# A change to a kernel

A Trainium2 kernel in raw Bass. Each change is traced through the code before it is run; then its result is given, and at the end why.

## The inputs

From the reference program:

~~~python
kernel_name = 'mk_flamingo_gated_d1_seqx_r4_7e32c1'
~~~

The reference program's inputs, by name, type and shape:

~~~text
x: float32 [8, 256, 512]
ctx_2048: float32 [8, 256, 512]
mask_BxSx4224_bf0: bool [8, 256, 1056]
g_xattn: float32 [1]
g_ffn: float32 [1]
L0_xattn_wq: float32 [512, 512]
L0_xattn_wk: float32 [512, 512]
L0_xattn_wv: float32 [512, 512]
L0_xattn_wo: float32 [512, 512]
L0_ffn_gate_w: float32 [64, 512]
L0_ffn_mask_up_w: float32 [8, 512, 8]
L0_ffn_gate_proj_w: float32 [8, 352, 512]
L0_ffn_up_proj_w: float32 [8, 352, 512]
L0_ffn_down_proj_w: float32 [8, 512, 352]
L0_ffn_inv_map: int32 [8, 8]
~~~

## The kernel

This version passes the check below. Parts that the changes do not touch are left out, as marked.

~~~python
from contextlib import ExitStack
import concourse.bass as bass
from concourse import mybir
ALU = mybir.AluOpType
ACT = mybir.ActivationFunctionType
AX = mybir.AxisListType
F32 = mybir.dt.float32
F32R = mybir.dt.float32r
I32 = mybir.dt.int32
P = 128
B, S, D = 8, 256, 512
DT = D // P
ST = S // P
NT = B * ST
N = B * S
KEYS = 2 * S
KT = KEYS // P
BANK = 512
E, G, GS, INNER = 64, 8, 8, 352
# ... lines 20 to 25 left out
QUADS = 2 * UNITS
# ... lines 27 to 32 left out
GROUP_A, GROUP_B, GROUP_C = slice(0, 3), slice(3, 6), slice(6, 8)
# ... lines 34 to 48 left out
def f32(ap):
    return ap.bitcast(F32)
# ... lines 51 to 55 left out
def accumulate(nc, out, pairs):
    for n, (stationary, moving) in enumerate(pairs):
        last = nc.tensor.matmul(out, stationary, moving, start=n == 0, stop=n == len(pairs) - 1)
# ... lines 59 to 61 left out
        self.engine, self.semaphore, self.per_turn = engine, semaphore, per_turn
    def begin(self, turn):
        self.before, self.n = turn * self.per_turn, 0
# ... lines 65 to 72 left out
        self.first = b == 0
        self.second = b == 1
        self.next = b is None or b + 1 < B
        self.back = b is None or b >= 1
        self.route = b is None or b >= 2
# ... lines 78 to 86 left out
def layer_program(nc, x, ctx_nat, ctx_t, w_qkvo, w_gate_up, w_down, mask_up, gate_t, inv_map, gains, out):
    with ExitStack() as stack:
# ... lines 89 to 151 left out
        sums_raw, sums_lo, sums_hi = [], [], []
# ... lines 153 to 168 left out
        kt_hi = a("kt_hi", [P, DT, KEYS], F32R)
        kt_lo = a("kt_lo", [P, DT, KEYS], F32R)
        at_context = a.at
        ctxt_raw = a("ctxt_raw", [P, DT, S], F32)
        ctx_raw = a("ctx_raw", [P, ST, D], F32)
        at_values = a.at
        v_hi = a("v_hi", [P, KT, D], F32R)
        v_lo = a("v_lo", [P, KT, D], F32R)
# ... lines 177 to 182 left out
        pt_lo = a("pt_lo", [P, KT, S], F32R)
        at_probs = a.at
        probs = a("probs", [P, ST, KEYS], F32)
        x2_raw = nc.alloc_sbuf_tensor_at("x2_raw", [P, DT, S], F32, offset=at_probs)
        at_ot = a.at
        ot_hi = a("ot_hi", [P, DT, S], F32R)
        ot_lo = a("ot_lo", [P, DT, S], F32R)
        w_raw = nc.alloc_sbuf_tensor_at("w_raw", [P, 2, DT, D], F32, offset=at_pt)
        x2r_hi = nc.alloc_sbuf_tensor_at("x2r_hi", [P, DT, S], F32R, offset=at_pt)
        x2r_lo = nc.alloc_sbuf_tensor_at("x2r_lo", [P, DT, S], F32R, offset=at_pt + width([P, DT, S]))
# ... lines 193 to 201 left out
        def piece_home(i):
            return i % 2 if i < PIECES else 2
# ... lines 204 to 248 left out
        bank = [stack.enter_context(nc.psum_tensor(f"bank{i}", [P, BANK], F32)) for i in range(8)]
# ... lines 250 to 272 left out
        s_kc_hi, s_kc_lo, s_vc_hi, s_vc_lo = map(sem, ("kc_hi", "kc_lo", "vc_hi", "vc_lo"))
# ... lines 274 to 276 left out
        s_x2, s_x2_hi, s_x2_lo, s_x2_raw = map(sem, ("x2_ready", "x2_hi_done", "x2_lo_done", "x2_raw_done"))
        s_x2_out, s_x2_raw_out, s_scal_out, s_soft_out = map(
# ... lines 279 to 288 left out
        s_piece_sum, s_piece_hi, s_piece_lo, s_piece_out = map(
            sem, ("piece_sums", "piece_hi", "piece_lo", "piece_stored"))
# ... lines 291 to 319 left out
        quads = [Quad(q) for q in range(QUADS)]
        block = stack.enter_context(nc.Block())
        @block.sync
        def _(sp):
# ... lines 324 to 332 left out
            sp.dma_start(ctxt_raw[:], ctx_t[0]).then_inc(s_ctxt_in, 16)
            sp.dma_start(ctx_raw[:], ctx_tiles[0]).then_inc(s_ctx_in, 16)
# ... lines 335 to 338 left out
            def store_x2(r, hi, lo):
                tokens = slice(r * S, (r + 1) * S)
                sp.wait_ge(s_x2_lo, 2 * r + 2)
                sp.dma_start(x2h_dram[:, :, tokens], f32(hi[:])).then_inc(s_x2_out, 16)
                sp.dma_start(x2l_dram[:, :, tokens], f32(lo[:])).then_inc(s_x2_out, 16)
                sp.wait_ge(s_x2_raw, r + 1)
                sp.dma_start(x2_dram[:, :, tokens], x2_raw[:]).then_inc(s_x2_raw_out, 16)
            def store_scalars(r):
                sp.wait_ge(s_scal, r + 1)
                sp.dma_start(scal_rows[r], scal_out[:].rearrange("p t j g -> p (t j g)"),
                             allow_slow_non_contiguous=True).then_inc(s_scal_out, 16)
            def store_soft(r):
                sp.wait_ge(s_st_sb, r + 1)
                sp.dma_start(soft_dram[:, :, r * S:(r + 1) * S], f32(soft_out[:])).then_inc(s_soft_out, 16)
# ... lines 353 to 359 left out
            def load_piece(i):
                first, second, _ = piece_tokens(i)
# ... lines 362 to 365 left out
                sp.wait_ge(s_x2_raw_out, 16 * (second // S + 1))
                for n, at in enumerate((first, second)):
                    sp.dma_start(sums_raw[piece_home(i)][:, n], x2_dram[:, :, at:at + PIECE]).then_inc(s_piece_in[piece_home(i)], 16)
            def store_piece(i):
                _, _, at = piece_tokens(i)
                sp.wait_ge(s_piece_lo, i + 1)
                for dram, part in ((th_dram, sums_hi), (tl_dram, sums_lo)):
                    sp.dma_start(dram[:, :, :, at:at + PIECE].rearrange("p t k n -> p (t k) n"),
                                 f32(part[piece_home(i)][:]).rearrange("p c k n -> p (c k) n")).then_inc(s_piece_out, 16)
            def load_block(s, order):
                which = ORDER[order]
                into = tokens_at(s, order)
                for part, (x2p_dram, tp_dram) in enumerate(((x2h_dram, th_dram), (x2l_dram, tl_dram))):
# ... lines 379 to 385 left out
            for b in range(B):
                if b == B - 1:
                    sp.wait_ge(s_piece_out, 32 * PIECES)
                    load_weights(quads[0])
# ... lines 390 to 392 left out
                if b >= 2:
                    store_x2(b - 2, ot_hi, ot_lo)
                if b >= 3:
                    store_scalars(b - 3)
                if b + 1 < B:
                    sp.wait_ge(s_kc_lo, b + 1)
                    sp.dma_start(ctxt_raw[:], ctx_t[b + 1]).then_inc(s_ctxt_in, 16)
# ... lines 400 to 405 left out
                if b + 1 < B:
                    sp.wait_ge(s_vc_lo, b + 1)
                    sp.dma_start(ctx_raw[:], ctx_tiles[b + 1]).then_inc(s_ctx_in, 16)
# ... lines 409 to 424 left out
            sp.wait_ge(s_kc_lo, B)
            sp.wait_ge(s_vc_lo, B)
            load_weights(quads[1])
# ... lines 428 to 432 left out
            load_weights(quads[2])
# ... lines 434 to 438 left out
            sp.wait_ge(s_scal_out, 16 * (B - 3))
            for j in range(2):
                load_scalars(0, j)
            for quad in quads:
                q, u, j = quad.q, quad.u, quad.j
                if 1 <= q < QUADS - 2:
                    sp.wait_ge(s_fw_lo, 3 * q + 3)
                    load_weights(quads[q + 2])
                if q + 1 < QUADS and not quads[q + 1].first_pass:
                    after = quads[q + 1]
                    sp.wait_ge(s_m3, q)
                    sp.dma_start(f32(a_stack[:, after.j]).rearrange("p m r -> p (m r)"),
                                 a_dram[2 * after.p + after.j]).then_inc(s_a_in[after.j], 16)
# ... lines 452 to 457 left out
                if q == 0:
                    store_x2(B - 2, x2r_hi, x2r_lo)
                if q == 2:
                    store_x2(B - 1, x2r_hi, x2r_lo)
# ... lines 462 to 472 left out
                if q == 21:
                    for order, read in enumerate((s_m1, s_m6)):
# ... lines 475 to 485 left out
                if q == 20:
                    sp.wait_ge(s_soft_out, 16 * B)
                    sp.wait_ge(s_scal_out, 16 * B)
# ... lines 489 to 491 left out
                if q == 21:
                    sp.wait_ge(s_m3, q)
                    load_soft(1, 0)
                    for order, read in enumerate((s_m2, s_p5, s_m7, s_m4)):
# ... lines 496 to 503 left out
                if q in (24, 25):
                    tiles = slice(4 * (q - 24), 4 * (q - 23))
                    sp.wait_ge(s_res, PAIRS * UNIT_TILES - UNIT_TILES + tiles.stop)
                    sp.dma_start(out_tiles[:, tiles, :], xres[:, tiles, :]).then_inc(s_out, 16)
            stores = [slice(UNIT_TILES, UNIT_TILES + 4)] + [slice(t, t + 1) for t in range(UNIT_TILES + 4, NT)]
# ... lines 509 to 513 left out
        def _(pool):
# ... lines 515 to 518 left out
                           base=0, channel_multiplier=0).then_inc(s_const, 1)
            pool.wait_ge(s_const, 1)
            nc.gpsimd.affine_select(out=ident[:], in_=ident[:], compare_op=ALU.not_equal, fill=1.0, base=0,
# ... lines 522 to 535 stand in the diff
            context_lo(1)
            pool.wait_ge(s_mu_hi, 3)
            nc.gpsimd.tensor_tensor(mu[:, :, :, A_REST], mu_raw[:], f32(mu[:, :, :, A_HI]), ALU.subtract).then_inc(s_mu_lo, 1)
            def weight_sums(quad):
                raw = raw_of(quad)
                pool.wait_ge(s_w_in[quad.q % 2], 16 * (quad.q // 2 + 1))
                nc.gpsimd.tensor_tensor(raw[:, W_S1], raw[:, W_U0], raw[:, W_U1], ALU.add).then_inc(s_sums, 1)
                nc.gpsimd.tensor_tensor(raw[:, W_S3], raw[:, W_G0], raw[:, W_U0], ALU.subtract).then_inc(s_sums, 1)
                pool.wait_ge(s_sums, 4 * quad.q + 1)
                nc.gpsimd.tensor_tensor(raw[:, W_S2], raw[:, W_S1], raw[:, W_G0], ALU.subtract).then_inc(s_sums, 1)
                pool.wait_ge(s_sums, 4 * quad.q + 3)
                nc.gpsimd.tensor_tensor(raw[:, W_S4], raw[:, W_G1], raw[:, W_S2], ALU.subtract).then_inc(s_sums, 1)
            def weight_low(quad, n, group):
                pool.wait_ge(s_fw_hi, 3 * quad.q + n + 1)
                nc.gpsimd.tensor_tensor(wgu_lo[:, group], raw_of(quad)[:, group], f32(wgu_hi[:, group]),
                                        ALU.subtract).then_inc(s_fw_lo, 1)
            def piece_sums(i):
                raw = sums_raw[piece_home(i)]
                chunk_0, chunk_1 = raw[:, 0], raw[:, 1]
                low, high = slice(0, 2), slice(2, 4)
                pool.wait_ge(s_piece_in[piece_home(i)], 32 * (i // 2 + 1 if i < PIECES else i - PIECES + 1))
                nc.gpsimd.tensor_tensor(chunk_0[:, low], chunk_1[:, low], chunk_0[:, low],
                                        ALU.subtract).then_inc(s_piece_sum, 1)
                pool.wait_ge(s_piece_sum, 4 * i + 1)
                nc.gpsimd.tensor_tensor(chunk_1[:, low], chunk_1[:, high], chunk_1[:, low],
                                        ALU.subtract).then_inc(s_piece_sum, 1)
                pool.wait_ge(s_piece_sum, 4 * i + 2)
                nc.gpsimd.tensor_tensor(chunk_1[:, high], chunk_1[:, high], chunk_0[:, low],
                                        ALU.subtract).then_inc(s_piece_sum, 1)
                pool.wait_ge(s_piece_sum, 4 * i + 3)
                nc.gpsimd.tensor_tensor(chunk_0[:, high], chunk_0[:, high], chunk_1[:, high],
# ... lines 567 to 584 stand in the diff
                pool.wait_ge(s_wd_hi, 2 * u + j + 1)
                hi, lo = wd_of(u)
                nc.gpsimd.tensor_tensor(lo[:, j], wd_raw[:, j], f32(hi[:, j]), ALU.subtract).then_inc(s_wd_lo, 1)
            def act_low(quad, c):
                hi, lo = at_block(quad.u, quad.j, c)
                pool.wait_ge(s_at_hi, 2 * quad.q + c + 1)
                nc.gpsimd.tensor_tensor(lo, tmp[quad.set][:, SUM_3 if c else ACTED], f32(hi),
                                        ALU.subtract).then_inc(s_at_lo, 1)
            weight_sums(quads[1])
            for quad in quads:
                q = quad.q
                if quad.j == 0 and quad.u >= 2:
                    for j in range(2):
                        wd_low(quad.u - 1, j)
# ... lines 599 to 607 stand in the diff
                    if q == 2:
# ... lines 609 to 616 stand in the diff
                    if q < 3:
                        weight_sums(quads[q + 2])
                    if q in (11, 13, 15, 17):
                        piece_sums(PIECES + (q - 11) // 2)
            for j in range(2):
                wd_low(UNITS - 1, j)
            act_low(quads[-1], 0)
            act_low(quads[-1], 1)
        @block.scalar
        def _(eng):
# ... lines 627 to 632 left out
            def weight_hi(m, j):
                eng.wait_ge(s_win[m][j], 16)
                nc.scalar.copy(half_of(w_hi(m), j), half_of(w_raw_of(m), j)).then_inc(s_w_hi, 1)
            def hi_of(ready, done, value, dst, src):
                eng.wait_ge(ready, value)
                nc.scalar.copy(dst, src).then_inc(done, 1)
            def norm_hi(b):
                for j in range(2):
                    hi_of(s_xnt, s_xnt_hi, 2 * b + j + 1, xnt_hi[:, 2 * j:2 * j + 2, :], bank[2 + j][:])
# ... lines 642 to 650 stand in the diff
            def token_exp(r):
                eng.wait_ge(s_centre, r + 1)
                nc.scalar.activation(prob[:], prob[:], ACT.Exp).then_inc(s_exp_tok, 1)
            def weights_copy(r, at=6):
                eng.wait_ge(s_wet, r + 1)
                nc.scalar.copy(we_t[:], bank[at][0:E, 0:S]).then_inc(s_wet_sb, 1)
# ... lines 657 to 659 left out
            def soft_copies(r):
                soft_half = soft.rearrange("p t (h e) -> p (t h) e", h=2)
                eng.wait_ge(s_soft, r + 1)
                nc.scalar.copy(stack_tok[:].rearrange("p t h (k e) -> p (t h) k e", e=HALF_E)[:, :, 0:3, :],
                               soft_half.unsqueeze(2).broadcast_to([P, 2 * ST, 3, HALF_E])).then_inc(s_soft_hi, 1)
            def soft_t_copy(r):
                eng.wait_ge(s_st, r + 1)
                nc.scalar.copy(soft_out[:], bank[7][:].rearrange("p (h n) -> p h n", h=2)).then_inc(s_st_sb, 1)
            def group_a(quad):
                return GROUP_A if quad.first_pass else GROUP_A_LATER
            def weight_high(quad, n, group):
                eng.wait_ge(s_sums, 4 * quad.q + 4)
                nc.scalar.copy(wgu_hi[:, group], raw_of(quad)[:, group]).then_inc(s_fw_hi, 1)
            def piece_high(i):
                eng.wait_ge(s_piece_sum, 4 * i + 4)
                nc.scalar.copy(sums_hi[piece_home(i)][:], sums_raw[piece_home(i)][:]).then_inc(s_piece_hi, 1)
            def iteration(b, part):
                r = b - 2
                for j in range(2):
                    hi_of(s_q, s_q_hi, 2 * b + j + 1, qt_hi[:, 2 * j:2 * j + 2, :], bank[j][:])
                if part.first:
                    for j in range(2):
# ... lines 682 to 697 stand in the diff
                    soft_exp(b - 3)
                    soft_copies(b - 3)
                if part.route:
                    logits_copy(r)
                if part.route:
                    out_hi(b - 1, stored=b - 1)
# ... lines 704 to 707 left out
                eng.wait_ge(s_ctx_in, 16 * (b + 1))
                nc.scalar.copy(v_hi[:, 0:ST, :], ctx_raw[:]).then_inc(s_vc_hi, 1)
                if part.route:
# ... lines 711 to 716 stand in the diff
                if part.route:
                    eng.wait_ge(s_x2_raw_out, 16 * (b - 1))
                for t in range(ST):
                    eng.wait_ge(s_bias, 2 * b + t + 1)
                    nc.scalar.activation(probs[:, t, :], bank[t][:], ACT.Exp, bias=exp_bias[:, t:t + 1],
                                         scale=SCALE, accum_out=row_sum[:, t:t + 1]).then_inc(s_exp, 1)
                    if part.first and t == 0:
# ... lines 724 to 733 stand in the diff
                    hi_of(s_pt, s_pt_hi, 2 * b + j + 1, pt_hi[:, 2 * j:2 * j + 2, :], bank[6 + j][:])
            for j in range(2):
# ... lines 736 to 741 left out
            nc.scalar.copy(gate_w[:, :, 0, :], gate_raw[:]).then_inc(s_gate_hi, 1)
            for b in range(B):
                iteration(b, Parts(b))
                if b == 1:
                    eng.wait_ge(s_mu, 16)
                    for copied in (A_HI, A_LO, A_HI_2):
                        nc.scalar.copy(mu[:, :, :, copied], mu_raw[:]).then_inc(s_mu_hi, 1)
            def act_high(quad, c):
                q, u, j = quad.q, quad.u, quad.j
                hi, _ = at_block(u, j, c)
# ... lines 752 to 757 left out
                else:
                    eng.wait_ge(s_x2_raw_out, 16 * B)
                nc.scalar.copy(hi, tmp[quad.set][:, SUM_3 if c else ACTED]).then_inc(s_at_hi, 1)
            def late_x2_hi(r, first):
                for j in range(2):
                    hi_of(s_x2, s_x2_hi, 2 * r + j + 1, x2r_hi[:, 2 * j:2 * j + 2, :], bank[first + j][:])
            def down_weights(u):
                hi, _ = wd_of(u)
                eng.wait_ge(s_wd_in, 16 * (u + 1))
                if 1 <= u < UNITS - 1:
# ... lines 768 to 774 stand in the diff
                nc.scalar.preload_act_table(ACT.Exp)
                if tokens is not None:
# ... lines 777 to 781 left out
            def first_sum(quad):
# ... lines 783 to 786 left out
                nc.scalar.copy(tmp[quad.set][:, SUM_1], bank[BANKS[quad.set][0]][:]).then_inc(s_s1, 1)
            for quad in quads:
                q, u, s = quad.q, quad.u, quad.s
                sums = tmp[quad.set]
                psum_a = bank[BANKS[quad.set][0]]
# ... lines 792 to 805 stand in the diff
                    exponentials(tokens=B - 2, groups=B - 3)
                if q == 5:
# ... lines 808 to 828 left out
                if q in (12, 14, 16, 18):
                    piece_high(PIECES + (q - 12) // 2)
                if after:
                    eng.wait_ge(s_m2, q + 1)
# ... lines 833 to 838 stand in the diff
                    down_weights(0)
                eng.wait_ge(s_c11, q + 1)
# ... lines 841 to 843 left out
                if after and q >= 1:
                    eng.wait_ge(s_m7, q + 1)
                    weight_high(after, 1, GROUP_B)
                if q == 0:
# ... lines 848 to 855 stand in the diff
                    eng.wait_ge(s_m3, q + 1)
                    weight_high(after, 2, GROUP_C)
# ... lines 858 to 863 left out
            act_high(quads[-1], 1)
        @block.vector
        def _(dve):
# ... lines 867 to 873 left out
            def rsqrt_of_variance(step, variance, y, width):
                v, z, bits = var_eps[:, 0:width], newton[:, 0:width], seed[:, 0:width]
                step(nc.vector.tensor_scalar(v, variance, EPS, None, ALU.add))
                step(nc.vector.tensor_scalar(bits, v.bitcast(I32), 1, None, ALU.logical_shift_right))
                step(nc.vector.tensor_scalar(bits, bits, -1.0, RSQRT_SEED, ALU.mult, ALU.add))
                step(nc.vector.tensor_copy(y, bits.bitcast(F32)))
                for _ in range(NEWTON):
                    step(nc.vector.tensor_tensor(z, y, y, ALU.mult))
                    step(nc.vector.scalar_tensor_tensor(out=z, in0=z, scalar=-0.5, in1=v, op0=ALU.mult, op1=ALU.mult))
                    step(nc.vector.scalar_tensor_tensor(out=y, in0=z, scalar=1.5, in1=y, op0=ALU.add, op1=ALU.mult))
            def norm_stats(t0, t1):
                for t in range(t0, t1):
                    if t < ST:
                        dve.wait_ge(s_x0[t], 16)
                    last = nc.vector.bn_stats(stats_x[:, t, :], xres[:, t, :])
                step(last)
                for t in range(t0, t1):
                    last = nc.vector.bn_aggr(mv[:, t, :], stats_x[:, t, :])
                step(last)
                rsqrt_of_variance(step, mv[:, t0:t1, 1], rstd[:, t0:t1], t1 - t0)
            def norm_apply(b):
                for t in range(ST):
                    n = ST * b + t
                    nc.vector.tensor_scalar(xn[:, t, :], xres[:, bass.ds(n, 1), :], mv[:, bass.ds(n, 1), 0],
                                            rstd[:, bass.ds(n, 1)], ALU.subtract, ALU.mult).then_inc(s_xn, 1)
            def lo_of(hi_done, done, value, dst, src, hi):
                dve.wait_ge(hi_done, value)
                nc.vector.tensor_tensor(dst, src, f32(hi), ALU.subtract).then_inc(done, 1)
            def norm_lo(b):
                for j in range(2):
                    at = slice(2 * j, 2 * j + 2)
                    lo_of(s_xnt_hi, s_xnt_lo, 2 * b + j + 1, xnt_lo[:, at, :], bank[2 + j][:], xnt_hi[:, at, :])
            def out_lo(b):
                for j in range(2):
                    at = slice(2 * j, 2 * j + 2)
                    lo_of(s_o_hi, s_o_lo, 2 * b + j + 1, ot_lo[:, at, :], bank[4 + j][:], ot_hi[:, at, :])
            def weight_lo(m, j):
                lo_of(s_w_hi, s_w_lo, 2 * m + j + 1, half_of(w_lo(m), j), half_of(w_raw_of(m), j), half_of(w_hi(m), j))
            def residual(b, t, first=4):
# ... lines 913 to 915 left out
                nc.vector.scalar_tensor_tensor(out=row, in0=bank[first + t][:], scalar=out_coef[:, t:t + 1], in1=row,
                                               op0=ALU.mult, op1=ALU.add).then_inc(s_x1, 1)
# ... lines 918 to 922 left out
            def norm2(r):
# ... lines 924 to 926 left out
                for t in range(ST):
                    last = nc.vector.bn_aggr(mv_2[:, t, :], stats_2[:, t, :])
                norm2_step(last)
                rsqrt_of_variance(norm2_step, mv_2[:, :, 1], rstd_2[:], ST)
                norm2_step.end()
                for t in range(ST):
                    n = ST * r + t
                    nc.vector.tensor_scalar(xn[:, t, :], xres[:, bass.ds(n, 1), :], mv_2[:, t, 0:1], rstd_2[:, t:t + 1],
                                            ALU.subtract, ALU.mult).then_inc(s_xn2, 1)
            def per_row(v, n):
                return v.unsqueeze(2).broadcast_to([P, v.shape[1], n])
            def route_centre(r, logits_bank):
# ... lines 939 to 944 left out
                nc.vector.tensor_tensor(prob[:], logits, per_row(tok_max[:], E), ALU.subtract).then_inc(s_centre, 1)
            def route_top(r):
# ... lines 947 to 949 left out
                route(nc.vector.tensor_reduce(tok_sum[:], prob[:], AX.X, ALU.add))
# ... lines 951 to 953 left out
                for t in range(ST):
                    last = nc.vector.max(top8[:, t, :], prob[:, t, :])
                route(last)
                apart()
                for t in range(ST):
                    last = nc.vector.match_replace(rest[:, t, :], top8[:, t, :], prob[:, t, :], 0.0)
                route(last)
                route.end()
                nc.vector.tensor_tensor(rest[:], prob[:], rest[:], ALU.subtract).then_inc(s_we, 1)
# ... lines 963 to 966 left out
            def route_groups(r):
                dve.wait_ge(s_flat_sb, r + 1)
                route = route_step[2]
                route.begin(r)
                route(nc.vector.tensor_scalar(soft, flat, 0.0, NEG_INF, ALU.is_equal, ALU.mult))
                route(nc.vector.tensor_tensor(soft, soft, flat, ALU.add))
                route(nc.vector.tensor_reduce(grp_max[:], soft_group, AX.X, ALU.max))
                nc.vector.tensor_tensor(soft_group, soft_group, per_row(grp_max[:], GS),
                                        ALU.subtract).then_inc(s_gcentre, 1)
            def route_scalars(r):
# ... lines 977 to 979 left out
                route(nc.vector.tensor_reduce(scal_flat, by_group, AX.X, ALU.add))
                nc.vector.tensor_scalar(scal_out[:].rearrange("p t h g -> p (t h g)"), scal_flat,
                                        gain[:, 1:2], None, ALU.mult).then_inc(s_scal, 1)
            def route_shares(r):
                route = route_step[2]
                dve.wait_ge(s_exp_grp, r + 1)
                route(nc.vector.tensor_reduce(grp_sum[:], soft_group, AX.X, ALU.add))
# ... lines 987 to 990 left out
            def route_stack(r):
                dve.wait_ge(s_soft_hi, r + 1)
                nc.vector.tensor_tensor(stack_tok[:, :, :, A_HI_2],
                                        soft.rearrange("p t (h e) -> p t h e", h=2),
                                        f32(stack_tok[:, :, :, A_HI]), ALU.subtract).then_inc(s_stack, 1)
# ... lines 996 to 1000 left out
            def piece_sums(i):
                raw = sums_raw[piece_home(i)]
                chunk_0, chunk_1 = raw[:, 0], raw[:, 1]
                low, high = slice(0, 2), slice(2, 4)
                dve.wait_ge(s_piece_in[piece_home(i)], 32 * (i // 2 + 1 if i < PIECES else i - PIECES + 1))
                nc.vector.tensor_tensor(chunk_0[:, low], chunk_1[:, low], chunk_0[:, low],
                                        ALU.subtract).then_inc(s_piece_sum, 1)
                dve.wait_ge(s_piece_sum, 4 * i + 1)
                nc.vector.tensor_tensor(chunk_1[:, low], chunk_1[:, high], chunk_1[:, low],
                                        ALU.subtract).then_inc(s_piece_sum, 1)
                dve.wait_ge(s_piece_sum, 4 * i + 2)
                nc.vector.tensor_tensor(chunk_1[:, high], chunk_1[:, high], chunk_0[:, low],
                                        ALU.subtract).then_inc(s_piece_sum, 1)
                dve.wait_ge(s_piece_sum, 4 * i + 3)
                nc.vector.tensor_tensor(chunk_0[:, high], chunk_0[:, high], chunk_1[:, high],
                                        ALU.subtract).then_inc(s_piece_sum, 1)
            def iteration(b, part):
                r = b - 2
# ... lines 1019 to 1026 stand in the diff
                key_lo(0)
                if part.route:
                    for j in range(2):
                        at = slice(2 * j, 2 * j + 2)
                        lo_of(s_x2_hi, s_x2_lo, 2 * r + j + 1, ot_lo[:, at, :], bank[4 + j][:], ot_hi[:, at, :])
                key_lo(1)
                if part.stack:
                    route_groups(b - 3)
# ... lines 1035 to 1037 left out
                if part.next and not part.first:
# ... lines 1039 to 1043 left out
                for t in range(ST):
                    lo_of(s_v_hi, s_v_lo, 2 * b + t + 1, v_lo[:, ST + t, :], bank[6 + t][:], v_hi[:, ST + t, :])
                if part.first:
# ... lines 1047 to 1053 stand in the diff
                    dve.wait_ge(s_scores, 2 * b + t + 1)
                    nc.vector.tensor_reduce(neg_max[:, t:t + 1], bank[t][:], AX.X, ALU.max,
                                            negate=True).then_inc(s_max, 1)
                    dve.wait_ge(s_max, 2 * b + t + 1)
                    nc.vector.tensor_scalar(exp_bias[:, t:t + 1], neg_max[:, t:t + 1], SCALE, None,
# ... lines 1059 to 1064 stand in the diff
                    dve.wait_ge(s_scal_out, 16 * (b - 2))
                if part.back:
                    dve.wait_ge(s_coef, b)
# ... lines 1068 to 1072 left out
                if part.back and part.next:
                    norm2(b - 1)
                coefficient(b)
                for j in range(2):
                    at = slice(2 * j, 2 * j + 2)
                    lo_of(s_pt_hi, s_pt_lo, 2 * b + j + 1, pt_lo[:, at, :], bank[6 + j][:], pt_hi[:, at, :])
                if part.first:
# ... lines 1080 to 1098 left out
            step(nc.vector.tensor_tensor(inv_f[:], inv_f[:], inv_neg[:], ALU.add))
            step(nc.vector.tensor_copy(expert_f[:], expert_i[:]))
            step(nc.vector.tensor_scalar(pick[:], inv_f[:], expert_f[:, 0:1], None, ALU.is_equal))
            step(nc.vector.tensor_tensor(fold[:], ident[:, 0:E], ident[:, E:2 * E], ALU.add))
# ... lines 1103 to 1108 left out
            def late_x2_lo(r, first):
                for j in range(2):
                    at = slice(2 * j, 2 * j + 2)
                    lo_of(s_x2_hi, s_x2_lo, 2 * r + j + 1, x2r_lo[:, at, :], bank[first + j][:], x2r_hi[:, at, :])
            def a_tile(quad):
# ... lines 1114 to 1120 left out
                nc.vector.tensor_tensor(scratch[:, DIFF], scratch[:, GATE], scratch[:, UP],
                                        ALU.subtract).then_inc(s_a_diff, 1)
# ... lines 1123 to 1128 left out
                nc.vector.tensor_tensor(a_stack[A_LO, j], scratch[A_LO], f32(a_stack[A_LO, j]),
                                        ALU.subtract).then_inc(s_a_st, 1)
# ... lines 1131 to 1136 left out
            def add_down(n):
# ... lines 1138 to 1140 left out
                nc.vector.tensor_tensor(row, row, bank[6 + t % 2][:], ALU.add).then_inc(s_res, 1)
            def piece_low(i):
                dve.wait_ge(s_piece_hi, i + 1)
                nc.vector.tensor_tensor(sums_lo[piece_home(i)][:], sums_raw[piece_home(i)][:], f32(sums_hi[piece_home(i)][:]),
                                        ALU.subtract).then_inc(s_piece_lo, 1)
            def second_sum(quad):
                q = quad.q
                sums = tmp[quad.set]
                dve.wait_ge(s_s1, q + 1)
                dve.wait_ge(s_m6, q + 1)
                nc.vector.tensor_tensor(sums[:, SUM_2], sums[:, SUM_1], bank[BANKS[quad.set][1]][:],
                                        ALU.add).then_inc(s_s2, 1)
            for quad in quads:
# ... lines 1154 to 1158 left out
                if q != 1:
                    second_sum(quad)
# ... lines 1161 to 1180 left out
                nc.vector.tensor_tensor(sums[:, SUM_3], sums[:, SUM_1], psum_b[:], ALU.add).then_inc(s_s3, 1)
                if q == 0:
                    dve.wait_ge(s_coef, B)
                    for t in range(ST):
                        residual(B - 1, t, first=6)
                dve.wait_ge(s_s3, q + 1)
                dve.wait_ge(s_m5, q + 1)
                nc.vector.tensor_tensor(sums[:, SUM_3], sums[:, SUM_3], psum_c[:], ALU.add).then_inc(s_c22, 1)
                if q == 0:
                    dve.wait_ge(s_x2, NT - 2)
                    norm2(B - 1)
                if q == 1:
# ... lines 1193 to 1201 stand in the diff
                if q == 5:
                    route_shares(B - 3)
                if q == 6:
# ... lines 1205 to 1207 left out
                if q == 8:
                    dve.wait_ge(s_scal_out, 16 * (B - 2))
                    route_groups(B - 2)
# ... lines 1211 to 1216 left out
                if q == 13:
                    dve.wait_ge(s_scal_out, 16 * (B - 1))
                    route_groups(B - 1)
# ... lines 1220 to 1223 left out
                if q == 17:
                    route_stack(B - 1)
                if q in (12, 14, 16, 18):
# ... lines 1227 to 1232 stand in the diff
                scaled(quad, 0, sums[:, ACTED])
# ... lines 1234 to 1240 stand in the diff
                        add_down(below + n)
                dve.wait_ge(s_silu_1, q + 1)
# ... lines 1243 to 1248 stand in the diff
                add_down(n)
        @block.tensor
        def _(pe):
            def mm(out_ap, pairs):
                return accumulate(nc, out_ap, pairs)
            def project_t(m, b0, ready, j):
                for e in (2 * j, 2 * j + 1):
                    last = mm(bank[b0 + e // 2][:, (e % 2) * S:(e % 2 + 1) * S],
                              split_products(lambda k: w_hi(m)[:, k, e * P:(e + 1) * P], lambda k: w_lo(m)[:, k, e * P:(e + 1) * P],
                                             lambda k: xnt_hi[:, k, :], lambda k: xnt_lo[:, k, :], range(DT)))
                    if e % 2:
                        last.then_inc(ready, 1)
            def transposes(src, b0, ready):
                for h in range(DT):
                    for t in range(ST):
                        last = nc.tensor.transpose(bank[b0 + h // 2][:, (h % 2) * S + t * P:(h % 2) * S + (t + 1) * P],
                                                   src[:, t, h * P:(h + 1) * P], ident[:])
                    if h % 2:
                        last.then_inc(ready, 1)
# ... lines 1268 to 1270 left out
            def attend(b, follows_output=False):
                pe.wait_ge(s_pt_lo, 2 * b + 2)
                pe.wait_ge(s_v_lo, 2 * b + 2)
                pe.wait_ge(s_vc_lo, b + 1)
                for d in range(DT):
                    if d == 2 and follows_output:
                        pe.wait_ge(s_x1, ST * b)
                    at = slice(d * P, (d + 1) * P)
                    last = mm(bank[4 + d // 2][:, (d % 2) * S:(d % 2 + 1) * S],
                              split_products(lambda k: v_hi[:, k, at], lambda k: v_lo[:, k, at],
                                             lambda k: pt_hi[:, k, :], lambda k: pt_lo[:, k, :], range(KT)))
                    if d % 2:
                        last.then_inc(s_o, 1)
            def output(t, first=4):
                at = slice(t * P, (t + 1) * P)
                mm(bank[first + t][:], split_products(lambda k: ot_hi[:, k, at], lambda k: ot_lo[:, k, at],
                                                  lambda k: w_hi(3)[:, k, :], lambda k: w_lo(3)[:, k, :],
                                                  range(DT))).then_inc(s_y, 1)
            def values(t):
                at = slice(t * P, (t + 1) * P)
# ... lines 1291 to 1293 left out
            def stack_transposes(r):
                pe.wait_ge(s_stack, r + 1)
                for h in range(2):
                    for t in range(ST):
                        last = nc.tensor.transpose(bank[7][:, h * S + t * P:h * S + (t + 1) * P],
                                                   f32(stack_tok[:, t, h, :]), ident[:])
                last.then_inc(s_st, 1)
            def logits(r, hi, lo, at=6):
                pe.wait_ge(s_x2_lo, 2 * r + 2)
                pe.wait_ge(s_gate_lo, 1)
                for k in range(DT):
                    for n, part in enumerate((hi, lo)):
                        last = nc.tensor.matmul(bank[at][:, 0:S], gate_w[:, k], part(k), start=k + n == 0,
                                                stop=k == DT - 1 and n == 1)
                last.then_inc(s_logit_t, 1)
            def logit_folds(logits_bank):
                for t in range(ST):
                    last = nc.tensor.matmul(bank[logits_bank][:, t * E:(t + 1) * E], logit_t[:, t * P:(t + 1) * P], fold[:],
                                            start=True, stop=True)
                last.then_inc(s_logit, 1)
            def weight_transposes(at=6):
                for t in range(ST):
                    last = nc.tensor.transpose(bank[at][0:E, t * P:(t + 1) * P], rest[:, t, :], ident[:])
                last.then_inc(s_wet, 1)
            def flat_products():
                for t in range(ST):
                    last = nc.tensor.matmul(bank[7][:, t * E:(t + 1) * E], we_t[:, t * P:(t + 1) * P], pick[:],
                                            start=True, stop=True)
                last.then_inc(s_flat, 1)
            def iteration(b, part):
                r = b - 2
                pe.wait_ge(s_xnt_lo, 2 * b + 2)
                if not part.first:
                    pe.wait_ge(s_exp, 2 * b)
                for j in range(2):
                    if part.first:
                        pe.wait_ge(s_w_lo, j + 1)
                    project_t(0, 0, s_q, j)
                if part.first:
# ... lines 1333 to 1337 left out
                    transposes(xn, 4, s_x2)
                project_t(1, 2, s_k, 1)
# ... lines 1340 to 1345 stand in the diff
                    stack_transposes(b - 3)
                if part.route:
                    pe.wait_ge(s_logit_sb, r + 1)
                    pe.wait_ge(s_q_lo, 2 * b + 2)
                if part.first:
# ... lines 1351 to 1361 left out
                pe.wait_ge(s_kc_lo, b + 1)
                if part.route:
                    pe.wait_ge(s_centre, r + 1)
                for t in range(ST):
                    at = slice(t * P, (t + 1) * P)
                    mm(bank[t][:], split_products(lambda k: qt_hi[:, k, at], lambda k: qt_lo[:, k, at],
                                                  lambda k: kt_hi[:, k, :], lambda k: kt_lo[:, k, :],
                                                  range(DT))).then_inc(s_scores, 1)
                    if part.first and t == 0:
                        norm_transposes(1)
                if part.route:
                    pe.wait_ge(s_v_lo, 2 * b + 1)
                    pe.wait_ge(s_we, r + 1)
                    if part.next:
                        norm_transposes(b + 1)
                    weight_transposes()
                elif part.first:
# ... lines 1379 to 1403 left out
            def product(out_bank, weights, quad, order, begins):
# ... lines 1405 to 1409 left out
                for n, (stationary, moving) in enumerate(pairs):
                    last = nc.tensor.matmul(out_bank[:], stationary, moving, start=begins and n == 0,
                                            stop=n == len(pairs) - 1, skip_group_check=True)
                return last
# ... lines 1414 to 1416 left out
            def a_products(quad, out_bank):
                for k in range(DT):
                    gate = W_G0 if k < 2 else W_G1
                    for n, w in enumerate((wgu_hi, wgu_lo)):
                        last = nc.tensor.matmul(out_bank[:, 0:2 * P].rearrange("p (m r) -> p m r", m=2), mu[:, k, quad.j, :],
                                                w[:, gate:gate + 3:2, k % 2, :], start=k + n == 0,
                                                stop=k == DT - 1 and n == 1)
                last.then_inc(s_a, 1)
            def down(n):
                u, t = divmod(n, UNIT_TILES)
                c, at = t // 4, slice(t % 4 * P, (t % 4 + 1) * P)
# ... lines 1428 to 1434 left out
                hi, lo = wd_of(u)
                mm(bank[6 + t % 2][:], split_products(lambda k: blocks[k][0][:, at], lambda k: blocks[k][1][:, at],
                                                      lambda k: hi[:, k, :], lambda k: lo[:, k, :],
                                                      range(2))).then_inc(s_down, 1)
            def late_tokens():
                return lambda k: x2r_hi[:, k, :], lambda k: x2r_lo[:, k, :]
# ... lines 1441 to 1448 left out
            def product_6(quad):
                q, psum_b = quad.q, banks_of(quad)[1]
                if q >= 2:
# ... lines 1452 to 1457 stand in the diff
                if q >= 2:
                    pe.wait_ge(s_c12, q - 1)
# ... lines 1460 to 1474 left out
            def product_7(quad):
                q, psum_b = quad.q, banks_of(quad)[1]
                pe.wait_ge(s_s2, q + 1)
                product(psum_b, W_S3, quad, 4, False).then_inc(s_m7, 1)
# ... lines 1479 to 1500 left out
            quad, after = quads[0], quads[1]
# ... lines 1502 to 1510 left out
            product_7(quad)
            for t in range(ST):
                output(t, first=6)
            soft_products(quad)
            product_4(quad)
            product_1(after)
            product_6(after)
            product_3(quad)
            pe.wait_ge(s_x1, NT)
# ... lines 1520 to 1527 stand in the diff
            transposes(xn, 6, s_x2)
# ... lines 1529 to 1534 stand in the diff
                q = quad.q
                below = 4 * (q - 2)
                early = early_tiles(q)
# ... lines 1538 to 1565 left out
                product_7(quad)
# ... lines 1567 to 1587 left out
def kernel(**inputs):
# ... lines 1589 to 1596 left out
    ctx_t = ctx.transpose(0, 2, 1).reshape(B, DT, P, S).transpose(0, 2, 1, 3)
# ... lines 1598 to 1619 left out
    out = nc.dram_tensor("out", (B, S, D), F32, kind="ExternalOutput").ap()
# ... lines 1621 to 1623 left out
~~~

## The check

Each version is built for the chip and then run in the instruction-level simulator with its race detector on. The run must end, and the outputs must be finite and agree with the reference within bounds. A version can fail by a data race, a semaphore race, a deadlock, NaN or inf, wrong values, a read of memory that it has not written, or a refusal by the build. The simulator fills memory that was never written with NaN and refuses most reads of bytes that still belong to an earlier tile.

## Change 1, to the kernel above

~~~diff
--- before.py
+++ after.py
@@ -522,14 +522,13 @@
                                     pattern=[[-1, P]], channel_multiplier=1).then_inc(s_ident, 1)
             def context_lo(b):
                 pool.wait_ge(s_kc_hi, b + 1)
-                nc.gpsimd.tensor_tensor(kt_lo[:, :, 0:S], ctxt_raw[:], f32(kt_hi[:, :, 0:S]),
-                                        ALU.subtract).then_inc(s_kc_lo, 1)
+                for k in range(DT):
+                    last = nc.gpsimd.tensor_tensor(kt_lo[:, k, 0:S], ctxt_raw[:, k], f32(kt_hi[:, k, 0:S]), ALU.subtract)
+                last.then_inc(s_kc_lo, 1)
                 pool.wait_ge(s_vc_hi, b + 1)
-                nc.gpsimd.tensor_tensor(v_lo[:, 0:ST, :], ctx_raw[:], f32(v_hi[:, 0:ST, :]),
-                                        ALU.subtract).then_inc(s_vc_lo, 1)
-            def x2_whole(r, hi, lo):
-                pool.wait_ge(s_x2_lo, 2 * r + 2)
-                nc.gpsimd.tensor_tensor(x2_raw[:], f32(hi[:]), f32(lo[:]), ALU.add).then_inc(s_x2_raw, 1)
+                for t in range(ST):
+                    last = nc.gpsimd.tensor_tensor(v_lo[:, t, :], ctx_raw[:, t], f32(v_hi[:, t, :]), ALU.subtract)
+                last.then_inc(s_vc_lo, 1)
             pool.wait_ge(s_gate_hi, 1)
             nc.gpsimd.tensor_tensor(gate_w[:, :, 1, :], gate_raw[:], f32(gate_w[:, :, 0, :]), ALU.subtract).then_inc(s_gate_lo, 1)
             context_lo(0)
@@ -567,18 +566,20 @@
                                         ALU.subtract).then_inc(s_piece_sum, 1)
             def piece_low(i):
                 pool.wait_ge(s_piece_hi, i + 1)
-                nc.gpsimd.tensor_tensor(sums_lo[piece_home(i)][:], sums_raw[piece_home(i)][:], f32(sums_hi[piece_home(i)][:]),
-                                        ALU.subtract).then_inc(s_piece_lo, 1)
+                for n in range(2):
+                    for k in (slice(0, 2), slice(2, 4)):
+                        last = nc.gpsimd.tensor_tensor(sums_lo[piece_home(i)][:, n, k], sums_raw[piece_home(i)][:, n, k],
+                                                       f32(sums_hi[piece_home(i)][:, n, k]), ALU.subtract)
+                last.then_inc(s_piece_lo, 1)
             for b in range(2, B):
                 if b == B - 1:
                     weight_sums(quads[0])
-                    for n, group in enumerate((GROUP_A, GROUP_B, GROUP_C)):
-                        weight_low(quads[0], n, group)
-                x2_whole(b - 2, ot_hi, ot_lo)
                 context_lo(b)
                 if b in (5, 6):
                     for i in (2 * (b - 5), 2 * (b - 5) + 1):
                         piece_low(i)
+            for n, group in enumerate((GROUP_A, GROUP_B, GROUP_C)):
+                weight_low(quads[0], n, group)
             def group_a(quad):
                 return GROUP_A if quad.first_pass else GROUP_A_LATER
             def wd_low(u, j):
@@ -599,9 +600,6 @@
                 if q >= 1:
                     act_low(quads[q - 1], 0)
                     act_low(quads[q - 1], 1)
-                if q == 2:
-                    pool.wait_ge(s_x2_raw_out, 16 * (B - 1))
-                    x2_whole(B - 1, x2r_hi, x2r_lo)
                 if q + 1 < QUADS:
                     after = quads[q + 1]
                     weight_low(after, 0, group_a(after))
@@ -609,8 +607,6 @@
                         for j in range(2):
                             wd_low(0, j)
                     weight_low(after, 1, GROUP_B)
-                    if q == 0:
-                        x2_whole(B - 2, x2r_hi, x2r_lo)
                     if 3 <= q < QUADS - 2:
                         weight_sums(quads[q + 2])
                     weight_low(after, 2, GROUP_C)
@@ -642,9 +638,12 @@
             def out_hi(b, stored=None):
                 if stored is not None:
                     eng.wait_ge(s_x2_out, 32 * stored)
-                    eng.wait_ge(s_x2_raw, stored)
                 for j in range(2):
                     hi_of(s_o, s_o_hi, 2 * b + j + 1, ot_hi[:, 2 * j:2 * j + 2, :], bank[4 + j][:])
+            def x2_whole(first):
+                for j in range(2):
+                    last = nc.scalar.copy(x2_raw[:, 2 * j:2 * j + 2, :], bank[first + j][:])
+                last.then_inc(s_x2_raw, 1)
             def logits_copy(r, at=6):
                 eng.wait_ge(s_logit_t, r + 1)
                 nc.scalar.copy(logit_t[:], bank[at][:, 0:S]).then_inc(s_logit_sb, 1)
@@ -682,16 +681,13 @@
                         weight_hi(3, j)
                 def key_hi(j):
                     hi_of(s_k, s_k_hi, 2 * b + j + 1, kt_hi[:, 2 * j:2 * j + 2, S:KEYS], bank[2 + j][:])
-                if b in (5, 6):
-                    piece_high(2 * (b - 5))
-                if not part.next:
-                    for n, group in enumerate((GROUP_A, GROUP_B, GROUP_C)):
-                        weight_high(quads[0], n, group)
                 key_hi(0)
                 if part.route:
                     for j in range(2):
                         hi_of(s_x2, s_x2_hi, 2 * r + j + 1, ot_hi[:, 2 * j:2 * j + 2, :], bank[4 + j][:])
                 key_hi(1)
+                if part.route:
+                    x2_whole(4)
                 eng.wait_ge(s_ctxt_in, 16 * (b + 1))
                 nc.scalar.copy(kt_hi[:, :, 0:S], ctxt_raw[:]).then_inc(s_kc_hi, 1)
                 if part.stack:
@@ -711,6 +707,9 @@
                     token_exp(r)
                 for t in range(ST):
                     hi_of(s_v, s_v_hi, 2 * b + t + 1, v_hi[:, ST + t, :], bank[6 + t][:])
+                if not part.next:
+                    for n, group in enumerate((GROUP_A, GROUP_B, GROUP_C)):
+                        weight_high(quads[0], n, group)
                 if part.first:
                     eng.wait_ge(s_w_lo, 8)
                     eng.wait_ge(s_gate_lo, 1)
@@ -724,10 +723,11 @@
                         norm_hi(1)
                 if part.route:
                     weights_copy(r)
-                if b in (5, 6):
-                    piece_high(2 * (b - 5) + 1)
                 if part.next and not part.first:
                     norm_hi(b + 1)
+                if b in (5, 6):
+                    piece_high(2 * (b - 5))
+                    piece_high(2 * (b - 5) + 1)
                 if part.stack:
                     eng.wait_ge(s_soft_out, 16 * (b - 2))
                 for j in range(2):
@@ -768,7 +768,6 @@
                     eng.wait_ge(s_down, UNIT_TILES * u)
                 elif u == 0:
                     eng.wait_ge(s_x2_out, 32 * B)
-                    eng.wait_ge(s_x2_raw, B)
                 for j in range(2):
                     nc.scalar.copy(hi[:, j], wd_raw[:, j]).then_inc(s_wd_hi, 1)
             def exponentials(tokens=None, groups=None):
@@ -792,14 +791,14 @@
                 after = quads[q + 1] if q + 1 < QUADS else None
                 if q != 1:
                     first_sum(quad)
+                if q == 1:
+                    logits_copy(B - 2)
                 if q >= 1:
                     act_high(quads[q - 1], 1)
                 if quad.j == 0 and u >= 2:
                     down_weights(u - 1)
                 if q == 0:
                     out_hi(B - 1, stored=B - 2)
-                if q == 1:
-                    logits_copy(B - 2)
                 if q == 2:
                     logits_copy(B - 1)
                 if q == 3:
@@ -833,6 +832,7 @@
                     weight_high(after, 0, group_a(after))
                 if q == 0:
                     late_x2_hi(B - 2, 4)
+                    x2_whole(4)
                     eng.wait_ge(s_m7, q + 1)
                     weight_high(after, 1, GROUP_B)
                 if q == 2:
@@ -848,8 +848,9 @@
                     first_sum(after)
                 if q == 1:
                     eng.wait_ge(s_x2_out, 32 * (B - 1))
-                    eng.wait_ge(s_x2_raw, B - 1)
                     late_x2_hi(B - 1, 6)
+                    eng.wait_ge(s_x2_raw_out, 16 * (B - 1))
+                    x2_whole(6)
                 if q == QUADS - 1:
                     down_weights(UNITS - 1)
                 if after:
@@ -1019,8 +1020,6 @@
                 for j in range(2):
                     at = slice(2 * j, 2 * j + 2)
                     lo_of(s_q_hi, s_q_lo, 2 * b + j + 1, qt_lo[:, at, :], bank[j][:], qt_hi[:, at, :])
-                if b in (5, 6):
-                    piece_sums(2 * (b - 5))
                 def key_lo(j):
                     at = slice(2 * j, 2 * j + 2)
                     lo_of(s_k_hi, s_k_lo, 2 * b + j + 1, kt_lo[:, at, S:KEYS], bank[2 + j][:], kt_hi[:, at, S:KEYS])
@@ -1047,7 +1046,7 @@
                     for j in range(2):
                         weight_lo(3, j)
                 if b in (5, 6):
-                    piece_sums(2 * (b - 5) + 1)
+                    piece_sums(2 * (b - 5))
                 if part.route:
                     route_top(r)
                 for t in range(ST):
@@ -1059,6 +1058,8 @@
                                             ALU.mult).then_inc(s_bias, 1)
                     if part.first and t == 0:
                         norm_lo(1)
+                if b in (5, 6):
+                    piece_sums(2 * (b - 5) + 1)
                 if part.next and not part.first:
                     norm_lo(b + 1)
                 if part.stack:
@@ -1193,9 +1194,6 @@
                     late_x2_lo(B - 1, 6)
                 for n in range(early):
                     add_down(below + n)
-                if q == 2:
-                    dve.wait_ge(s_scal_out, 16 * (B - 3))
-                    route_groups(B - 3)
                 if q == 3:
                     route_scalars(B - 3)
                     route_top(B - 2)
@@ -1227,6 +1225,8 @@
                     piece_low(PIECES + (q - 12) // 2)
                 dve.wait_ge(s_m4, q + 1)
                 nc.vector.tensor_tensor(sums[:, SUM_1], sums[:, SUM_1], psum_b[:], ALU.add).then_inc(s_c21, 1)
+                if q == 0:
+                    second_sum(quads[1])
                 dve.wait_ge(s_c21, q + 1)
                 dve.wait_ge(s_silu_0, q + 1)
                 nc.vector.tensor_tensor(sums[:, ACTED], sums[:, ACTED], sums[:, SUM_1], ALU.mult).then_inc(s_prod, 1)
@@ -1234,7 +1234,6 @@
                 dve.wait_ge(s_m3, q + 1)
                 nc.vector.tensor_tensor(sums[:, SUM_2], sums[:, SUM_2], psum_c[:], ALU.add).then_inc(s_c12, 1)
                 if q == 0:
-                    second_sum(quads[1])
                     a_tile(quads[1])
                 if q >= 2:
                     for n in range(early, 3):
@@ -1243,6 +1242,9 @@
                 dve.wait_ge(s_c22, q + 1)
                 nc.vector.tensor_tensor(sums[:, SUM_3], sums[:, SUM_3], sums[:, SUM_2], ALU.mult).then_inc(s_prod, 1)
                 scaled(quad, 1, sums[:, SUM_3])
+                if q == 2:
+                    dve.wait_ge(s_scal_out, 16 * (B - 3))
+                    route_groups(B - 3)
                 if q >= 2:
                     add_down(below + 3)
             for n in range(UNIT_TILES * (UNITS - 1), UNIT_TILES * UNITS):
@@ -1340,6 +1342,8 @@
                 if part.route:
                     pe.wait_ge(s_pt_lo, 2 * b)
                     logits(r, lambda k: ot_hi[:, k, :], lambda k: ot_lo[:, k, :])
+                if part.route:
+                    pe.wait_ge(s_x2_raw, r + 1)
                 if part.back:
                     attend(b - 1)
                 if part.stack:
@@ -1452,6 +1456,7 @@
                     pe.wait_ge(s_c21, q - 1)
                 if q == 1:
                     pe.wait_ge(s_x2_lo, NT - 2)
+                    pe.wait_ge(s_x2_raw, B - 1)
                 product(psum_b, W_S2, quad, 1, True).then_inc(s_m6, 1)
             def masked_products(quad):
                 q, psum_c = quad.q, banks_of(quad)[2]
@@ -1520,8 +1525,8 @@
             logits(B - 2, *late_tokens())
             product_2(after)
             masked_products(after)
+            product_7(after)
             product_5(after)
-            product_7(after)
             soft_products(after)
             pe.wait_ge(s_logit_sb, B - 1)
             pe.wait_ge(s_xn2, NT)
@@ -1529,6 +1534,7 @@
             product_4(after)
             product_3(after)
             pe.wait_ge(s_x2_lo, NT)
+            pe.wait_ge(s_x2_raw, B)
             logit_folds(7)
             logits(B - 1, *late_tokens())
             for quad in quads[2:]:
~~~

### Trace

1. Hunks in order.
- Pool `context_lo`: per-k and per-t subtracts into `kt_lo`, `v_lo`, with one increment on the last. Pool `x2_whole` removed.
- Pool `piece_low`: four slices. `weight_low(quads[0])` moves behind the loop. The late Pool `x2_whole` calls go.
- Scalar: `out_hi` and `down_weights` lose the `s_x2_raw` waits. A new `x2_whole(first)` copies two banks into `x2_raw`. It is called with 4 in the route iterations and at q 0, and with 6 at q 1.
- Scalar: `piece_high`, `weight_high(quads[0])` and `logits_copy(B-2)` move.
- Vector: `piece_sums`, `route_groups(B-3)` and `second_sum(quads[1])` move.
- PE: waits on `s_x2_raw` are added in the iteration, in `product_6` at q 1, and before the `logit_folds(7)` that precedes `logits(B - 1, *late_tokens())`. `product_7(after)` now precedes `product_5(after)`, where `after` is quads[1].

2. `context_lo`. k 0..3 and t 0..1 cover the old ranges, in SBUF on Pool. Is one increment on the last enough? Each Q7 core serves its own 16 partitions and starts the next instruction after its own share, and completion joins all eight. The last completion therefore covers the earlier slices. `piece_low` covers n 0..1 and k 0:2, 2:4, four slices with one count, so `s_piece_lo` keeps its value.

3. `x2_raw` lies at `at_probs` and is 4*256*4 = 4096 bytes, as `probs` is (2*512*4). Can the Scalar write at b=2 hit `probs` of b=1 still being read? Scalar itself waited for `s_pt` 2b+2 = 4 at the end of b=1, so the transposes are done. At b=7 the previous store is covered by `s_x2_raw_out, 16 * (b - 1)` awaited at b=6 (80, five stores). The same wait at b=7 (96) covers the copy at q 0, and q 1 waits for 112. Counts reach 6 after b=7, then 7, then 8. These match the store waits `r + 1` and PE's `B - 1` and `B`.

4. Does PE overwrite bank 4 or 5 before the new copies have read them? `pe.wait_ge(s_x2_raw, r + 1)` stands before `attend(b - 1)`, so no. At q 1 `wait s_x2_raw, B - 1` precedes the product into psum_b, and banks 6 and 7 are held by the wait for B before `logit_folds(7)`. The BANKS table is left out, so whether `product_1(after)` could touch 4 or 5 earlier is not visible; the old wait for the lows stood at the same place.

5. Another engine on those banks: Vector runs `lo_of(s_x2_hi, ..., bank[4 + j][:])` once `s_x2_hi` arrives. Scalar, after `key_hi(1)`, reads bank 4 and then 5 with no wait on `s_x2_lo`. Nothing printed orders the two reads. The Trainium skill's PSUM page counts Scalar read against Vector read on one bank and quadrant as a collision. At q 0 `x2_whole(4)` directly follows `late_x2_hi`, so Scalar can read bank 4 or 5 beside `late_x2_lo`. Whether the check reports two reads is not known from the printed text, so this stays a possible fault.

6. Is there a cycle through the late copies? Scalar at q 1 waits for `s_x2_raw_out` 112. That needs SP's `store_x2(B - 2)` at its q 0, which needs `s_x2_lo` 14 and `s_x2_raw` 7, both given in q 0. The neighbouring `s_x2_out` wait (224) already needed the same SP call. No cycle appears.

7. `second_sum(quads[1])` before `s_prod` of q 0 needs `s_s1` 2 and `s_m6` 2. PE issues `product_1(after)` and `product_6(after)` before `product_3(quad)`. Scalar reaches `first_sum(after)` after the `s_c11` block; lines 841 to 843 are left out, so a wait on `s_prod` there cannot be excluded. The later `s_m3` wait already required `product_6(after)` to have run, so its x2 lows come earlier on Vector. No cycle is shown.

8. Now the swap: `product_7(after)` and then `product_5(after)`. `product_7` waits for `s_s2` 2, given by the moved `second_sum`, and `psum_b` was read before it is extended. Who reuses the weights? Scalar, for q 1:
`eng.wait_ge(s_m7, q + 1)` then `weight_high(after, 1, GROUP_B)`, writing `wgu_hi[:, 3:6]` for quads[2]. The only product count awaited there is `s_m7` 2. Formerly that count was raised after `product_5` of quads[1], so it covered that read too.

9. Which group holds the weight of `product_5`? The sums are Winograd's: S1 = U0+U1, S2 = S1-G0, S3 = G0-U0, S4 = G1-S2. `product_6` takes W_S2 and `product_7` takes W_S3, which fits the scheme. Product 5 then takes W_S1, product 4 takes U1 and product 3 takes S4. Its own body is left out, so the placement is inferred from the guards.
- Group A is overwritten after `s_m2`. `product_2(after)` precedes `product_5(after)`, so W_S1 in A would already have been unprotected.
- Products 4 and 3 run after `s_m7`, so U1 and S4 must be in group C (6:8), which waits on `s_m3`. That fills both places of C.
- `gate:gate+3:2` pairs G with U two places on. With U1 at 6, G1 is 4; G0 0, S2 1 and U0 2 fill A. Group B is then 3, 4, 5 with S1, G1 and S3.
So `product_5` reads `wgu_hi` and `wgu_lo` inside GROUP_B.

10. Does something else hold Scalar until `s_m5` reaches 2? Before the copy it waits for `s_sums` 12 (Pool sums on raw weights), `s_m2` 2 and `s_c11` 2. The printed `s_m5` wait belongs to Vector's `s_c22`, which comes after the `s_s3` step. The q-1 work in `act_high(quads[0], 1)` concerns quad 0. `x2_whole(6)` comes after the copy. Of these only `s_c11` 2 could imply that `product_5(quads[1])` has finished; where PE raises it is left out.

11. By hand: PE finishes `product_7` of quad 1, `s_m7` = 2, and starts `product_5` streaming from slot S1. If `s_c11` does not hold it, Scalar may already be waiting for 2 and begins `wgu_hi[:, 3:6]` with quads[2]'s data. Pool would follow with `weight_low(after, 1, GROUP_B)` on `s_fw_hi`, overwriting `wgu_lo`. Both writes would then be unordered with PE's reads, in SBUF.

12. Remaining moves. `piece_sums`, then `piece_high`, then `piece_low` keep their counts, with Pool waiting after `context_lo(b)`. `weight_high(quads[0])` still precedes its Pool lows. `route_groups(B-3)` moves within q 2, before `route_scalars(B-3)` at q 3. `logits_copy(B-2)` needs PE's `logits(B - 2)`, issued before the quads[1] products that follow. None shows a fault.

13. Weighing: the surest fault is the swap, unless `s_c11` 2 covers `product_5` of quads[1], since the release of GROUP_B on `s_m7` no longer does. An unordered write over weights being read should be reported as a data race. The unordered Scalar and Vector reads of banks 4 and 5 point to the same class. Wrong values would come only behind it. The remaining doubt is the left-out weight table, the body of `product_5` and the place where `s_c11` is raised.

Verdict before the run: it fails with a data race (chance of passing: 12 in 100).

### Result

The version failed with a data race.

~~~text
PsumBankConflict: PSUM bank conflict (core 0): Activation READ(bank4) and the earlier DVE READ(bank4) both use PSUM bank 4, partitions 0-31, and nothing orders them: the earlier instruction is DVE instruction #158 and engine Activation is only synchronized with DVE instructions through #150.
Prior Instruction I-3464 : DVE TensorTensor wait:S[x2_hi_done]>=1 out=[dt.float32r@ot_lo_114_set:[[1024, 128], [1, 512]]] in=[dt.float32@bank4_set:[[512, 128], [1, 512]], dt.float32@ot_hi_113_set:[[1024, 128], [1, 512]]] op=AluOpType.subtract  update:S[x2_lo_done]++1
Current Instruction I-1712 : ACT TensorCopy out=[dt.float32@x2_raw_112_set:[[1024, 128], [1, 512]]] in=[dt.float32@bank4_set:[[512, 128], [1, 512]]] 
~~~

## Trying a fix

Step 5 found this: Vector's `lo_of` (#158, beyond Scalar's known #150) and Scalar's `x2_whole(4)` both read bank 4. The copy needs a wait on `s_x2_lo`; the late copies too. Steps 8 to 11's GROUP_B release gets `s_m5` beside `s_m7` as a precaution.

~~~diff
--- before.py
+++ after.py
@@ -641,5 +641,6 @@
                 for j in range(2):
                     hi_of(s_o, s_o_hi, 2 * b + j + 1, ot_hi[:, 2 * j:2 * j + 2, :], bank[4 + j][:])
-            def x2_whole(first):
+            def x2_whole(r, first):
+                eng.wait_ge(s_x2_lo, 2 * r + 2)
                 for j in range(2):
                     last = nc.scalar.copy(x2_raw[:, 2 * j:2 * j + 2, :], bank[first + j][:])
@@ -688,5 +689,5 @@
                 key_hi(1)
                 if part.route:
-                    x2_whole(4)
+                    x2_whole(r, 4)
                 eng.wait_ge(s_ctxt_in, 16 * (b + 1))
                 nc.scalar.copy(kt_hi[:, :, 0:S], ctxt_raw[:]).then_inc(s_kc_hi, 1)
@@ -833,5 +834,5 @@
                 if q == 0:
                     late_x2_hi(B - 2, 4)
-                    x2_whole(4)
+                    x2_whole(B - 2, 4)
                     eng.wait_ge(s_m7, q + 1)
                     weight_high(after, 1, GROUP_B)
@@ -843,4 +844,5 @@
                 nc.scalar.activation(sums[:, ACTED], psum_a[:], ACT.Silu).then_inc(s_silu_0, 1)
                 if after and q >= 1:
+                    eng.wait_ge(s_m5, q + 1)
                     eng.wait_ge(s_m7, q + 1)
                     weight_high(after, 1, GROUP_B)
@@ -851,5 +853,5 @@
                     late_x2_hi(B - 1, 6)
                     eng.wait_ge(s_x2_raw_out, 16 * (B - 1))
-                    x2_whole(6)
+                    x2_whole(B - 1, 6)
                 if q == QUADS - 1:
                     down_weights(UNITS - 1)
~~~

Each copy now follows both of Vector's low reads: counts 2r + 2 in the loop, then 14 and 16. Those lows need only earlier Scalar copies, so no cycle shows. The `s_m5` wait implies what `s_m7` implied before the swap; the `s_c11` wait ahead of it already does. The remaining risk is a left-out line: a Vector step before the late lows that waits on later Scalar work, or another hidden fault in the moved steps. Chance of passing: 77 in 100.

The patched version passed the check.

The run confirms that the bank reads are now ordered and no cycle arises; the patched version was not run on a chip. The patch cures the fault but adds more order than needed: `2 * r + 2` holds the j=0 copy, which needs only `2 * r + 1`, until Vector has read both banks, giving up that overlap. The `s_m5` wait rests on a guess at left-out lines; the `s_c11` wait ahead of it makes it redundant.

## Why change 1 failed

The rule, from the message, is that two reads of one PSUM bank on the same partitions (0-31 here) by different engines need an order. Before the change `x2_whole` stood on Pool after `pool.wait_ge(s_x2_lo, 2 * r + 2)` and added `hi` and `lo` in SBUF, so it read no bank. The Trainium skill's PSUM page agrees for a chip: ScalarE and VectorE reads overlapping on one bank and quadrant raise `PSUM_COLLISION` and mostly return wrong data.

The trace in hindsight. The forecast was right in class, but its ranked cause was not the reported one. Step 5 had the real pair and left it "a possible fault", in doubt whether two reads are reported; the result settles that they are.

Step 13's "the surest fault is the swap" is wrong: `soft_products(after)`, which PE issues after `product_5(after)`, raises `s_c11` to 2, and Scalar waits for that before the GROUP_B copy. It rests on step 9's placement of W_S1 in GROUP_B, an inference from left-out lines. The patched version keeps the swap but adds the `s_m5` wait, so its pass does not show whether the swap races without it. Step 7's doubt about a cycle through `s_prod` is settled: the patched version ends.

To carry over. When a copy is changed to read a PSUM bank directly instead of SBUF, list every other engine that reads or writes that bank in the same 32-partition quadrant, and find the wait that orders each pair, reads against reads included.
